# A change to a kernel

A Trainium2 kernel in raw Bass. Each change is traced through the code before it is run; then its result is given, and at the end why.

## The inputs

From the reference program:

~~~python
kernel_name = 'mk_prb_d1_jaxref_r4_d80e76'
~~~

The reference program's inputs, by name, type and shape:

~~~text
L0_attn_x: float32 [8, 1024, 256]
L0_attn_Wq: float32 [256, 512]
L0_attn_Wk: float32 [256, 512]
L0_attn_Wv: float32 [256, 256]
L0_attn_Wo: float32 [256, 256]
L0_attn_lambda_q1: float32 [16]
L0_attn_lambda_k1: float32 [16]
L0_attn_lambda_q2: float32 [16]
L0_attn_lambda_k2: float32 [16]
L0_attn_gamma: float32 [256]
L0_attn_beta: float32 [256]
L0_ffn_q_node_w: float32 [15, 256]
L0_ffn_q_node_b: float32 [15]
L0_ffn_q_w1: float32 [16, 256, 64]
L0_ffn_q_b1: float32 [16, 64]
L0_ffn_q_w2: float32 [16, 64, 256]
L0_ffn_q_b2: float32 [16, 256]
L0_ffn_k_node_w: float32 [15, 256]
L0_ffn_k_node_b: float32 [15]
L0_ffn_k_w1: float32 [16, 256, 64]
L0_ffn_k_b1: float32 [16, 64]
L0_ffn_k_w2: float32 [16, 64, 256]
L0_ffn_k_b2: float32 [16, 256]
L0_ffn_v_node_w: float32 [15, 256]
L0_ffn_v_node_b: float32 [15]
L0_ffn_v_w1: float32 [16, 256, 64]
L0_ffn_v_b1: float32 [16, 64]
L0_ffn_v_w2: float32 [16, 64, 256]
L0_ffn_v_b2: float32 [16, 256]
~~~

## The kernel

This version passes the check below. Parts that the changes do not touch are left out, as marked.

~~~python
import math
from contextlib import ExitStack
import numpy as np
import concourse.bass as bass
from concourse import mybir
F32 = mybir.dt.float32
BF16 = mybir.dt.bfloat16
F32R = mybir.dt.float32r
F16 = mybir.dt.float16
I32 = mybir.dt.int32
ALU = mybir.AluOpType
ACT = mybir.ActivationFunctionType
AX = mybir.AxisListType
P = 128
BATCH, SEQ, DIM = 8, 1024, 256
KC = DIM // P
TT = SEQ // P
CH = 512
# ... lines 19 to 22 left out
HEADS, HD = 16, 16
PARTS = 4
SETS = BATCH * HEADS // 2
PER_BATCH = SETS // BATCH
TILES = PER_BATCH // 2
# ... lines 28 to 31 left out
KS = TERMS * HD
# ... lines 33 to 46 left out
SCALE = HD ** -0.5
# ... lines 48 to 115 left out
def load_parts(eng, scratch, dst, n, a, done):
    t, half = n // 2, n % 2
    for i, part in enumerate((TERM_Q, TERM_K)[a]):
        for h in range(2):
            at = 64 * half + 32 * h
            src = scratch["split"][t, a, part, at:at + 32, :]
            row = HALF * h + HD * i
            eng.dma_start(dst[row:row + HD, a], src.rearrange("(m d) t -> d m t", d=HD)).then_inc(done, 16)
# ... lines 124 to 128 left out
def route_stage(nc, ctx, ps, x, w, scratch, exp_scale, rows):
# ... lines 130 to 189 left out
    dchain, pchain = sem("dchain"), sem("pchain")
# ... lines 191 to 220 left out
    def pair(b, u):
        return b * (QK_UNITS // NCH) + u // NCH
    with nc.Block() as block:
        @block.sync
        def _(sp):
# ... lines 226 to 244 left out
            for b in range(BATCH):
# ... lines 246 to 251 left out
                for u in range(NCH - 1, QK_UNITS, NCH):
                    wait_unit(sp, dve_read, "qk", b, u)
                    t, a = u // NCH // 2, u // NCH % 2
                    n = pair(b, u) % SPLIT_RING
                    nc.sync.dma_start(scratch["split"][b * TILES + t, a].rearrange("s p t -> p s t"), parts[:, n]
                                      ).then_inc(parts_out[n], 16)
                    if pair(b, u) < FILLS:
                        fill(pair(b, u))
# ... lines 260 to 415 left out
        def _(act):
# ... lines 417 to 423 left out
            def read_qk(b, u):
                t, a, cols = u // NCH // 2, u // NCH % 2, slice(u % NCH * CH, (u % NCH + 1) * CH)
                p = pair(b, u)
# ... lines 427 to 452 left out
        def _(pool):
            LINKS = 4
            def inverse_std(b):
                at, done = b % 2, LINKS * b
                pool.wait_ge(var_ready, b + 1)
                nc.gpsimd.tensor_tensor(rstd[:, at], var[:, at], power, ALU.pow).then_inc(pchain, 1)
                pool.wait_ge(pchain, done + 1)
                nc.gpsimd.tensor_tensor(tmp, rstd[:, at], rstd[:, at], ALU.mult).then_inc(pchain, 1)
                pool.wait_ge(pchain, done + 2)
                nc.gpsimd.tensor_tensor(tmp, tmp, var[:, at], ALU.mult).then_inc(pchain, 1)
                pool.wait_ge(pchain, done + 3)
                nc.gpsimd.tensor_scalar(tmp, tmp, -0.5, 1.5, ALU.mult, ALU.add).then_inc(pchain, 1)
                pool.wait_ge(pchain, done + 4)
# ... lines 466 to 479 left out
        def _(dve):
# ... lines 481 to 507 left out
            def qk_low(b, u):
                t, a, cols = u // NCH // 2, u // NCH % 2, slice(u % NCH * CH, (u % NCH + 1) * CH)
                n = pair(b, u) % SPLIT_RING
# ... lines 511 to 809 left out
def mix_stage(nc, ctx, ps, w, scratch, out, leaf, start):
# ... lines 811 to 814 left out
    prob = ar.take(2, SEQ)
# ... lines 816 to 832 left out
    for b in range(BATCH):
        for t in range(TT):
            V_USES += [("prob", b, 2 * t), ("prob", b, 2 * t + 1)]
# ... lines 836 to 841 left out
    with nc.Block() as block:
# ... lines 843 to 868 left out
        def _(pe):
# ... lines 870 to 893 left out
            def turn_prob(b, t):
                pe.wait_ge(a_used, a_at(b, t) + 2)
                for h in range(2):
                    bank = take_v(v_at["prob", b, 2 * t + h])
                    for q in range(4):
                        kt = 4 * h + q
                        last = nc.tensor.transpose(bank[:, q * P:(q + 1) * P], prob[:, t % 2, kt * P:(kt + 1) * P], ident)
                    last.then_inc(v_full, 1)
            def values(b, t):
                pe.wait_ge(v_used, v_at["prob", b, 2 * t + 1] + 1)
# ... lines 904 to 927 left out
        def _(act):
# ... lines 929 to 937 left out
            for b in range(BATCH):
                for t in range(TT):
# ... lines 940 to 942 left out
                    if n >= 2:
                        act.wait_ge(v_used, v_at["prob", (n - 2) // TT, 2 * ((n - 2) % TT) + 1] + 1)
                    bk = a_at(b, t) % 4 * CH
                    nc.scalar.activation(prob[:, t % 2, :], ps[:, bk:bk + SEQ], ACT.Exp, scale=FFN_SCALE,
# ... lines 947 to 951 left out
        def _(dve):
# ... lines 953 to 962 left out
            def turned_prob(b, t):
                for h in range(2):
                    k = v_at["prob", b, 2 * t + h]
# ... lines 966 to 991 left out
def attention_stage(nc, ctx, base, ps, w, scratch, out, exp_scale, leaf, first):
# ... lines 993 to 995 left out
    vaug = ar.take(2, TT, HEADS, 32)
    vrows = ar.take(TT, DIM)
    prob = ar.take(2, PARTS, CH)
# ... lines 999 to 1001 left out
    osum = ar.take(NCH, 4, PARTS, HD + 1)
    linv = ar.take(NCH, 4, PARTS)
    lres, minus_one = ar.take(4, PARTS), ar.take(4, PARTS)
    omul = ar.take(4, PARTS, HD)
    oset = ar.take(TT, DIM)
# ... lines 1007 to 1013 left out
    lam_in = ar.take(4, HD)
    lam_prod = ar.take(HD)
# ... lines 1016 to 1030 left out
    score_full, exp_done = sem("score_full"), sem("exp_done")
    value_done, value_copied = sem("value_done"), sem("value_copied")
    nmax_ready, mparts_ready, shift_in = sem("nmax_ready"), sem("mparts_ready"), sem("shift_in")
    oset_ready = sem("oset_ready")
    zeros_ready, vaug_ready, sign_ready = (
        sem("zeros_ready"), sem("vaug_ready"), sem("sign_ready"))
    dchain, pchain, mchain, ochain = (
        sem("dchain"), sem("pchain"), sem("mchain"), sem("ochain"))
    score = ps[:, 0:4 * CH].rearrange("p (a b) -> p a b", a=PARTS)
    value_bank = ps[:, 4 * CH:5 * CH]
    aux_bank = [ps[:, (5 + n) * CH:(6 + n) * CH] for n in range(AUX)]
    aux_half = [a.bitcast(F16) for a in aux_bank]
    SCORES = 2 * STEPS * PER_BATCH
    VALUES = STEPS * PER_BATCH
    def extras(s, step, tail):
# ... lines 1046 to 1048 left out
        if step == SHIFT_STEP and not (tail and s == PER_BATCH - 1):
# ... lines 1050 to 1057 left out
    def rows(s, step, tail):
        target, first = row_target(s, step)
        return [] if tail and target >= PER_BATCH else [("max", first + n) for n in range(4)]
# ... lines 1061 to 1063 left out
    def all_uses(tail):
        return [(s, step, one) for s in range(PER_BATCH) for step in range(STEPS) for one in uses(s, step, tail)]
# ... lines 1066 to 1068 left out
    LAST = BATCH - 1
# ... lines 1070 to 1091 left out
    with nc.Block() as block:
        @block.sync
        def _(sp):
# ... lines 1095 to 1113 left out
            consts.load(nc.sync, w, consts_in)
            load_set(2)
            wait_read(sp, PROLOGUE.index(("shift", 0, 0)))
            place_shift(0)
            def load_rows(b):
                nc.sync.dma_start(token_rows, scratch["xn"][b]).then_inc(rows_in, 16)
                nc.sync.dma_start(token_places, scratch["posi"][b]).then_inc(rows_in, 16)
            load_rows(0)
            def store_group(i, h, group):
                sp.wait_ge(groups[h].y_ready, i + 2)
                groups[h].store(nc.sync, out, group)
            def body(i, tail):
                batch = (i + LAST) % BATCH
                for s in range(PER_BATCH):
                    n = i * PER_BATCH + s
                    sp.wait_ge(score_full, 2 * STEPS * n + 1)
                    if n + 3 < SETS:
                        load_set(n + 3)
                    if s == 0:
                        for h in range(2):
                            sp.wait_ge(groups[h].y_ready, i + 1)
                            groups[h].load(nc.sync, w["x"], 2 * batch + h)
                    if s == 1 and not tail:
                        sp.wait_ge(v_made, TT * (i + 1))
                        load_v(i + 1)
                    if n + 1 < SETS:
                        wait_read(sp, place(i, s, SHIFT_STEP, "shift", 0))
                        place_shift((n + 1) % RING)
                    if s == 2 and tail:
                        leaf.load_weights(nc.sync, w, scratch)
                    if s in (2, 3):
                        store_group(i, s - 2, 2 * batch + s - 2)
                    if s == PER_BATCH - 1 and not tail:
                        sp.wait_ge(scattered, (i + 1) * (16 * TT * NFFF))
                        load_rows(i + 1)
            for i in range(BATCH):
                body(i, i == LAST)
            sp.wait_ge(scattered, BATCH * (16 * TT * NFFF))
            for g in range(leaf.SLOTS):
                leaf.load_rows(nc.sync, scratch, g)
            for h in range(2):
                sp.wait_ge(groups[h].y_ready, BATCH + 1)
                groups[h].load(nc.sync, w["x"], 2 * LAST + h)
            for h in range(2):
                store_group(BATCH, h, 2 * LAST + h)
            for h in range(2):
                sp.wait_ge(groups[h].stored, 16 * (BATCH + 1) + 1)
        @block.tensor
        def _(pe):
            def turn_shift(n, bank):
                pe.wait_ge(mparts_ready, n + 1)
                for qt in range(TT):
                    last = nc.tensor.transpose(aux_half[bank][0:2 * PARTS, qt * P:(qt + 1) * P],
                                               mparts[:, qt].rearrange("p a b -> p (a b)"), identh)
                last.then_inc(extra_full, 1)
            def turn_o(c, n, bank):
                pe.wait_ge(value_copied, n + 2)
                for q in range(4):
                    last = nc.tensor.transpose(aux_bank[bank][:, q * P:(q + 1) * P], osb[:, c, q * P:(q + 1) * P],
                                               ident)
                last.then_inc(extra_full, 1)
            def turn_group(i, h, q, bank):
                if q == 0:
                    pe.wait_ge(oset_ready, i * (2 * PER_BATCH) + (2 + h))
                groups[h].turn(nc, aux_bank[bank], oset, 4 * h + 2 * q, ident).then_inc(extra_full, 1)
            def scores(i, s, step, m):
                c, kt = step // TT, step % TT
                g = 2 * (STEPS * s + step)
                if step == 0 and m == 0:
                    pe.wait_ge(shift_in, (i * PER_BATCH + (s + 1)) * 64)
                pe.wait_ge(exp_done, i * SCORES + (g + m + 1))
                for h in (1, 0):
                    at = slice(HALF * h, HALF * h + KM)
                    last = nc.tensor.matmul(score[:, 2 * m + h, :], ring[s % RING][at, 1, m, kt * P:(kt + 1) * P],
                                            ring[s % RING][at, 0, m, c * CH:(c + 1) * CH], start=True, stop=True)
                last.then_inc(score_full, 1)
            def values(i, s, step):
                c, kt = step // TT, step % TT
                pe.wait_ge(exp_done, i * SCORES + (2 * (STEPS * s + step) + 2 + 2))
                if kt == 0:
# ... lines 1194 to 1200 stand in the diff
                                            tile_position=(0, 32 * j))
                last.then_inc(value_done, 1)
            for k, (kind, n, number) in enumerate(PROLOGUE):
                wait_free(pe, k)
                pe.wait_ge(consts_in, 16 * (2 + 2 * RING + 3))
                turn_shift(n, k % AUX)
# ... lines 1207 to 1213 stand in the diff
                wait_free(pe, k)
                if kind == "shift":
                    turn_shift(i * PER_BATCH + (s + 1), bank)
                elif kind == "o":
                    turn_o(number, i * (2 * PER_BATCH) + (2 * s + (0 if number else 1)), bank)
                elif kind in ("turn0", "turn1"):
                    turn_group(i, int(kind[-1]), number, bank)
                elif kind in ("out0", "out1"):
                    h = int(kind[-1])
                    wait_read(pe, place(i, *GROUP_PLACES[f"turn{h}"][number // 2], f"turn{h}", number // 2))
                    groups[h].project(nc, aux_bank[bank], number).then_inc(extra_full, 1)
                else:
                    target = row_target(s, step)[0]
                    if number == 0:
                        pe.wait_ge(slot_in[target % RING], 16 * LOADS * ((i * PER_BATCH + target) // RING + 1))
                    row_scores(nc, aux_bank[bank], ring[target % RING], number).then_inc(rows_full, 1)
            def body(i, tail):
                k = START[i]
                for s in range(PER_BATCH):
                    for step in range(STEPS):
                        todo = uses(s, step, tail)
                        early = 2 if rows(s, step, tail) else 0
                        scores(i, s, step, 0)
                        if early:
                            use(i, k, s, step, *todo[0])
                        scores(i, s, step, 1)
                        if early:
                            use(i, k + 1, s, step, *todo[1])
                        if step > 0:
                            values(i, s, step - 1)
                        elif s > 0:
                            values(i, s - 1, STEPS - 1)
                        else:
                            values(i, -1, STEPS - 1)
                        for n in range(early, len(todo)):
                            use(i, k + n, s, step, *todo[n])
                        k += len(todo)
            for i in range(BATCH):
                body(i, i == LAST)
            values(LAST, PER_BATCH - 1, STEPS - 1)
            for n, (kind, number) in enumerate(EPILOGUE):
                k = START[BATCH] + n
                wait_free(pe, k)
                if kind == "o":
                    turn_o(1, BATCH * 2 * PER_BATCH, k % AUX)
                elif kind in ("turn0", "turn1"):
                    turn_group(BATCH, int(kind[-1]), number, k % AUX)
                else:
                    h = int(kind[-1])
                    wait_read(pe, START[BATCH] + EPILOGUE.index((f"turn{h}", number // 2)))
                    groups[h].project(nc, aux_bank[k % AUX], number).then_inc(extra_full, 1)
        @block.scalar
        def _(act):
            def copy_values(i, s, c):
                act.wait_ge(value_done, i * VALUES + (STEPS * s + TT * (c + 1) + 2))
                nc.scalar.activation(osb[:, c, :], value_bank, ACT.Copy).then_inc(value_copied, 1)
            def read_shift(n, bank):
                if n > 0:
                    act.wait_ge(shift_in, n * 64)
                nc.scalar.activation(mrow[0:2 * PARTS, :], aux_half[bank][0:2 * PARTS, :], ACT.Copy).then_inc(bank_used[bank], 1)
            def read_o(c, n, bank):
                act.wait_ge(oset_ready, n + 1)
                src = aux_bank[bank].rearrange("p (q j d) -> p q j d", q=4, j=PARTS)
                nc.scalar.activation(osum[:, c], src[:, :, :, 0:HD + 1], ACT.Copy).then_inc(bank_used[bank], 1)
            def read_group(i, kind, number, bank):
                h = int(kind[-1])
                if kind[:-1] == "turn":
                    groups[h].read_turned(nc, aux_bank[bank], number).then_inc(bank_used[bank], 1)
                else:
                    if number == 0:
                        act.wait_ge(groups[h].stored, i * 16 + 1)
                    groups[h].read_projected(nc, aux_bank[bank], number).then_inc(bank_used[bank], 1)
            act.wait_ge(lam_dots, 1)
            nc.scalar.activation(lam_exp, lam_dot, ACT.Exp).then_inc(lam_exps, 1)
            act.wait_ge(extra_full, 1)
            read_shift(0, PROLOGUE.index(("shift", 0, 0)) % AUX)
            def read(i, s, kind, number, bank):
                if kind == "shift":
                    read_shift(i * PER_BATCH + (s + 1), bank)
                elif kind == "o":
                    read_o(number, i * (2 * PER_BATCH) + (2 * s + (0 if number else 1)), bank)
                else:
                    read_group(i, kind, number, bank)
            def body(i, tail):
                k = START[i]
                for s in range(PER_BATCH):
                    for step in range(STEPS):
                        g = STEPS * s + step
                        act.wait_ge(value_done, i * VALUES + (g + 1))
                        for h in range(2):
                            act.wait_ge(score_full, i * SCORES + (2 * g + h + 2))
                            nc.scalar.activation(prob[:, step % 2, 2 * h:2 * h + 2, :], score[:, 2 * h:2 * h + 2, :],
                                                 ACT.Exp, scale=exp_scale[:, s % 2, s // 2:s // 2 + 1]
                                                 ).then_inc(exp_done, 1)
                        if step == TT:
                            copy_values(i, s, 0)
                        if step == 0:
                            copy_values(i, s - 1, 1)
                        for kind, number in uses(s, step, tail):
                            if not is_row(kind):
                                act.wait_ge(extra_full, extras_before(k) + 1)
                                read(i, s, kind, number, k % AUX)
                            k += 1
            for i in range(BATCH):
                body(i, i == LAST)
            copy_values(LAST, PER_BATCH - 1, 1)
            for n, (kind, number) in enumerate(EPILOGUE):
                k = START[BATCH] + n
                act.wait_ge(extra_full, extras_before(k) + 1)
                if kind == "o":
                    read_o(1, BATCH * 2 * PER_BATCH, k % AUX)
                else:
                    read_group(BATCH, kind, number, k % AUX)
        @block.gpsimd
        def _(pool):
            def split_max(n):
                pool.wait_ge(nmax_ready, n + 1)
                neg = mparts.rearrange("p t j s -> p s j t")
                zero = zeros.rearrange("p (j t) -> p j t", j=PARTS)
                nc.gpsimd.tensor_tensor(mrest, nmax, unit, ALU.mult).then_inc(mchain, 1)
                pool.wait_ge(mchain, n * 2 + 1)
                nc.gpsimd.tensor_tensor(neg[:, 0], mrest, zero, ALU.add).then_inc(mchain, 1)
                pool.wait_ge(mchain, n * 2 + 2)
                nc.gpsimd.tensor_tensor(neg[:, 1], mrest, neg[:, 0], ALU.subtract).then_inc(mparts_ready, 1)
            def join_maps(n, s, c):
                total, done = osum[:, c, :, :, HD], n * 6
                nc.gpsimd.tensor_tensor(linv[:, c], total, minus_one, ALU.pow).then_inc(ochain, 1)
                pool.wait_ge(ochain, done + 1)
                nc.gpsimd.tensor_tensor(lres, linv[:, c], total, ALU.mult).then_inc(ochain, 1)
                pool.wait_ge(ochain, done + 2)
                nc.gpsimd.tensor_scalar(lres, lres, -1.0, 2.0, ALU.mult, ALU.add).then_inc(ochain, 1)
                pool.wait_ge(ochain, done + 3)
                nc.gpsimd.tensor_tensor(linv[:, c], linv[:, c], lres, ALU.mult).then_inc(ochain, 1)
                pool.wait_ge(ochain, done + 4)
                nc.gpsimd.tensor_tensor(linv[:, c], linv[:, c], sign, ALU.mult).then_inc(ochain, 1)
                pool.wait_ge(ochain, done + 5)
                nc.gpsimd.tensor_tensor(omul, osum[:, c, :, :, 0:HD],
                                        linv[:, c].unsqueeze(3).to_broadcast([P, 4, PARTS, HD]), ALU.mult
                                        ).then_inc(ochain, 1)
                pool.wait_ge(ochain, done + 6)
                maps = omul.rearrange("p q (m h) d -> p q m h d", m=2)
                dst = oset[:, 4 * c:4 * c + 4, 32 * s:32 * s + 32].rearrange("p q (h d) -> p q h d", h=2)
                nc.gpsimd.tensor_tensor(dst, maps[:, :, 0], maps[:, :, 1], ALU.add).then_inc(oset_ready, 1)
            def scatter(t, f):
                nc.gpsimd.indirect_dma_start(scratch["sorted_x"], bass.IndirectOffsetOnAxis(ap=token_places[:, t, f:f + 1], axis=0),
                                             token_rows[:, t], None).then_inc(scattered, 16)
            def make_v(b):
                pool.wait_ge(v_in, 16 * (b + 1))
# ... lines 1362 to 1375 stand in the diff
                for s in range(PER_BATCH):
                    n = i * PER_BATCH + s
                    if s == 1:
                        pool.wait_ge(extra_full, extras_before(group_end(i, 1, "turn")) + 1)
                    wait_read(pool, place(i, s, 5, "o", 1))
                    join_maps(2 * n, (s - 1) % PER_BATCH, 1)
                    if n + 1 < SETS:
                        if n > 0:
                            wait_read(pool, place(*divmod(n - 1, PER_BATCH), SHIFT_STEP, "shift", 0))
                        split_max(n + 1)
                    if s == 0:
                        pool.wait_ge(extra_full, extras_before(group_end(i, 0, "turn")) + 1)
                    wait_read(pool, place(i, s, 11, "o", 0))
                    join_maps(2 * n + 1, s, 0)
                    if s in (1, 2):
                        groups[s - 1].inverse_std(nc, pool, i)
                        groups[s - 1].finish(nc, pool, nc.gpsimd, i)
                    if s == 3 and not tail:
                        pool.wait_ge(value_done, i * VALUES + 2)
                        make_v(i + 1)
                    each = TT * NFFF // 6
                    if 1 <= s <= 6:
                        if s == 1:
                            pool.wait_ge(rows_in, i * 32 + 32)
                        for m in range(each * (s - 1), each * s):
                            scatter(m // NFFF, m % NFFF)
            for i in range(BATCH):
                body(i, i == LAST)
            wait_read(pool, START[BATCH] + EPILOGUE.index(("o", 1)))
            join_maps(BATCH * 2 * PER_BATCH, PER_BATCH - 1, 1)
            for h in range(2):
                groups[h].inverse_std(nc, pool, BATCH)
        @block.vector
        def _(dve):
            link = Chain(dve, dchain)
            for n in range(AUX):
                nc.vector.memset(linv[:, 0, n], 0.0).then_inc(bank_used[n], 1)
            nc.vector.memset(lam[:, 0:1], 0.0).then_inc(value_done, 1)
            nc.vector.memset(linv[:, 1], 0.0).then_inc(value_copied, 1)
            nc.vector.memset(nmax, 0.0).then_inc(score_full, 1)
            nc.vector.memset(unit, 1.0 / SHIFT_UNIT)
            nc.vector.memset(zeros, 0.0).then_inc(zeros_ready, 1)
            for h in range(2):
                nc.vector.memset(groups[h].var, 0.0).then_inc(groups[h].y_ready, 1)
                nc.vector.memset(groups[h].power, -0.5).then_inc(groups[h].stored, 1)
            nc.vector.memset(minus_one, -1.0)
            link(nc.vector.memset(sign, 0.0))
            for j in (0, 1):
                ins = nc.vector.memset(sign[:, :, j], 1.0)
            link(ins)
            def lam_products():
                dve.wait_ge(lam_loaded, 64)
                for n in range(2):
                    link(nc.vector.tensor_tensor(lam_prod, lam_in[:, 2 * n], lam_in[:, 2 * n + 1], ALU.mult))
                    ins = nc.vector.tensor_reduce(lam_dot[:, n:n + 1], lam_prod, AX.X, ALU.add)
                    if n == 0:
                        link(ins)
                ins.then_inc(lam_dots, 1)
            def lam_signs():
                dve.wait_ge(lam_exps, 1)
                link(nc.vector.tensor_tensor(lam, lam_exp[:, 0:1], lam_exp[:, 1:2], ALU.subtract))
                link(nc.vector.tensor_scalar(lam, lam, LAMBDA_INIT, -1.0, ALU.add, ALU.mult))
                for j in (2, 3):
                    ins = nc.vector.tensor_scalar(sign[:, :, j], sign[:, :, j], lam, None, ALU.add)
                ins.then_inc(sign_ready, 1)
            def read_max(odd, number, bank):
                h, m, qt, c = row_place(number)
                nc.vector.tensor_reduce(halfmax[:, odd, 2 * m + h, qt, c:c + 1], aux_bank[bank], AX.X, ALU.max
                                        ).then_inc(bank_used[bank], 1)
            def join_max(odd, n):
# ... lines 1446 to 1451 stand in the diff
                k = START[i]
                for s in range(PER_BATCH):
                    for step in range(STEPS):
                        for kind, number in uses(s, step, tail):
                            if is_row(kind):
                                dve.wait_ge(rows_full, rows_before[k] + 1)
                                target = row_target(s, step)[0]
                                read_max(target % 2, number, k % AUX)
                                if number == MAXIMA - 1:
                                    wait_read(dve, k)
                                    join_max(target % 2, i * PER_BATCH + target)
                            k += 1
                        for h in range(2):
                            if (s, step) == (1, 1 if h == 0 else 14):
                                wait_read(dve, group_end(i, h, "out"))
                                groups[h].stats(nc, link)
            for i in range(BATCH):
                body(i, i == LAST)
            for h in range(2):
                wait_read(dve, START[BATCH] + EPILOGUE.index((f"out{h}", 3)))
                groups[h].stats(nc, link)
            for h in range(2):
                groups[h].finish(nc, dve, nc.vector, BATCH)
class GroupConsts:
    def __init__(self, ar):
        self.wo = ar.take(KC, DIM)
        self.gamma = ar.take(DIM)
        self.beta = ar.take(DIM)
    def load(self, sp, w, done):
        sp.dma_start(self.wo, w["wo"]).then_inc(done, 16)
        sp.dma_start(self.gamma, w["gamma"].partition_broadcast(P)).then_inc(done, 16)
        sp.dma_start(self.beta, w["beta"].partition_broadcast(P)).then_inc(done, 16)
class OutputGroup:
    G = 4
    LINKS = 2
    POOL_LINKS = 9
    def __init__(self, nc, ctx, ar, consts, prefix):
        G = self.G
        self.consts = consts
        self.sum_in = ar.take(G, DIM)
        self.oT = ar.take(G, KC, P)
        self.y = ar.take(G, DIM)
        self.bn = ar.take(G, 6)
        self.mv = ar.take(G, 2)
        self.var, self.power, self.rstd, self.tmp = ar.take(G), ar.take(G), ar.take(G), ar.take(G)
        def sem(name):
            return ctx.enter_context(nc.semaphore(prefix + name))
        self.sum_ready, self.stored = sem("sum_ready"), sem("stored")
        self.var_ready = sem("var_ready")
        self.pchain, self.y_ready = sem("group_pchain"), sem("y_ready")
    def tokens(self, a, g):
        return a.rearrange("b (h t p) d -> (b h) p t d", p=P, t=self.G)[g]
    def load(self, sp, x, g):
        sp.dma_start(self.sum_in, self.tokens(x, g)).then_inc(self.sum_ready, 16)
    def store(self, sp, out, g):
        sp.dma_start(self.tokens(out, g), self.y).then_inc(self.stored, 16)
    def turn(self, nc, bank, oset, tt, ident):
        for n in range(2 * KC):
            kc = n % KC
            last = nc.tensor.transpose(bank[:, n * P:(n + 1) * P], oset[:, tt + n // KC, kc * P:(kc + 1) * P], ident)
        return last
    def project(self, nc, bank, q):
        for kc in range(KC):
            last = nc.tensor.matmul(bank[:, 0:DIM], self.oT[:, q, kc], self.consts.wo[:, kc],
                                    start=kc == 0, stop=kc == KC - 1)
        return last
    def read_turned(self, nc, bank, q):
        return nc.scalar.activation(self.oT[:, 2 * q:2 * q + 2].rearrange("p q a b -> p (q a b)"), bank, ACT.Copy)
    def read_projected(self, nc, bank, q):
        return nc.scalar.activation(self.y[:, q], bank[:, 0:DIM], ACT.Copy)
    def stats(self, nc, link):
        for q in range(self.G):
            ins = nc.vector.bn_stats(self.bn[:, q], self.y[:, q])
        link(ins)
        for q in range(self.G):
            ins = nc.vector.bn_aggr(self.mv[:, q], self.bn[:, q])
        link(ins)
        nc.vector.tensor_scalar(self.var, self.mv[:, :, 1], LN_EPS, None, ALU.add).then_inc(self.var_ready, 1)
    def inverse_std(self, nc, pool, n):
        done = n * self.POOL_LINKS
        pool.wait_ge(self.var_ready, n + 1)
        nc.gpsimd.tensor_tensor(self.rstd, self.var, self.power, ALU.pow).then_inc(self.pchain, 1)
        pool.wait_ge(self.pchain, done + 1)
        nc.gpsimd.tensor_tensor(self.tmp, self.rstd, self.rstd, ALU.mult).then_inc(self.pchain, 1)
        pool.wait_ge(self.pchain, done + 2)
        nc.gpsimd.tensor_tensor(self.tmp, self.tmp, self.var, ALU.mult).then_inc(self.pchain, 1)
        pool.wait_ge(self.pchain, done + 3)
        nc.gpsimd.tensor_scalar(self.tmp, self.tmp, -0.5, 1.5, ALU.mult, ALU.add).then_inc(self.pchain, 1)
        pool.wait_ge(self.pchain, done + 4)
        nc.gpsimd.tensor_tensor(self.rstd, self.rstd, self.tmp, ALU.mult).then_inc(self.pchain, 1)
    def finish(self, nc, eng, ops, n):
        done = n * self.POOL_LINKS
        wide = [P, self.G, DIM]
        eng.wait_ge(self.pchain, done + 5)
        ops.tensor_tensor(self.y, self.y, self.mv[:, :, 0:1].to_broadcast(wide), ALU.subtract).then_inc(self.pchain, 1)
        eng.wait_ge(self.pchain, done + 6)
        ops.tensor_tensor(self.y, self.y, self.rstd.unsqueeze(2).to_broadcast(wide), ALU.mult).then_inc(self.pchain, 1)
        eng.wait_ge(self.pchain, done + 7)
        ops.tensor_tensor(self.y, self.y, self.consts.gamma.unsqueeze(1).to_broadcast(wide), ALU.mult).then_inc(self.pchain, 1)
        eng.wait_ge(self.pchain, done + 8)
        ops.tensor_tensor(self.y, self.y, self.consts.beta.unsqueeze(1).to_broadcast(wide), ALU.add).then_inc(self.pchain, 1)
        eng.wait_ge(self.pchain, done + 9)
# ... lines 1554 to 1589 left out
def build(nc, args):
    with ExitStack() as ctx:
# ... lines 1592 to 1601 left out
        ps = ctx.enter_context(nc.psum_tensor("psum", [P, 8 * CH], F32))
# ... lines 1603 to 1609 left out
                base = inner.enter_context(nc.sbuf_tensor("arena", [P, ATTENTION_WORDS], F32))
# ... lines 1611 to 1666 left out
~~~

## The check

Each version is built for the chip and then run in the instruction-level simulator with its race detector on. The run must end, and the outputs must be finite and agree with the reference within bounds. A version can fail by a data race, a semaphore race, a deadlock, NaN or inf, wrong values, a read of memory that it has not written, or a refusal by the build. The simulator fills memory that was never written with NaN and refuses most reads of bytes that still belong to an earlier tile. The race detector takes semaphore waits and drains, with what follows from them, as order. Queue order serves between TensorE's matmuls and transposes, except in the row-tile case below; on another engine it does not order a compute instruction's write after an earlier compute instruction's read, whatever the distance. It also counts as data races, when nothing orders them, two engines on one PSUM bank and 32-partition quadrant, reads included; two matmuls from different row tiles of one tiling mode into one bank and quadrant; and two Pool instructions in which different Q7 cores both read or both write the same 16 partitions, the cores being counted from each operand's start partition. A wait on an engine's compute instruction covers its earlier compute instructions. Most reads of SBUF or PSUM bytes last written under another tensor's name are refused, padding included.

## Change 1, to the kernel above

~~~diff
--- before.py
+++ after.py
@@ -1194,7 +1194,7 @@
                     pe.wait_ge(value_copied, i * (2 * PER_BATCH) + (2 * s + c + 2))
                 if s == 0 and step == 0:
                     pe.wait_ge(v_made, TT * (i + 1))
-                batch, pair = (i, s) if s >= 0 else (max(i - 1, 0), s % PER_BATCH)
+                batch, pair = (i, s) if s >= 0 else (i - 1, s % PER_BATCH)
                 for j in range(PARTS):
                     last = nc.tensor.matmul(value_bank[32 * j:32 * j + 32, :], vaug[:, batch % 2, kt, 2 * pair + j % 2, :],
                                             prob[:, step % 2, j, :], start=kt == 0, stop=kt == TT - 1,
@@ -1207,7 +1207,7 @@
             pe.wait_ge(vaug_ready, 1)
             pe.wait_ge(exp_done, 2)
             for j in range(PARTS):
-                nc.tensor.matmul(value_bank[32 * j:32 * j + 32, :], vaug[:, 0, TT - 1, j, :], prob[:, 1, j, :],
+                nc.tensor.matmul(value_bank[32 * j:32 * j + 32, :], vaug[:, 1, TT - 1, j, :], prob[:, 1, j, :],
                                  start=True, stop=False, tile_position=(0, 32 * j))
             def use(i, k, s, step, kind, number):
                 bank = k % AUX
@@ -1362,14 +1362,13 @@
                 for t in range(TT):
                     nc.gpsimd.tensor_copy(vaug[:, b % 2, t, :, 0:HD], vrows[:, t].rearrange("p (h d) -> p h d", h=HEADS)
                                           ).then_inc(v_made, 1)
-            nc.gpsimd.memset(vaug, 0.0).then_inc(pchain, 1)
-            nc.gpsimd.memset(prob, 1.0).then_inc(exp_done, 2)
-            nc.gpsimd.memset(oset, 0.0).then_inc(oset_ready, 2)
+            pool.wait_ge(zeros_ready, 1)
+            split_max(0)
+            nc.gpsimd.memset(vaug[:, 1, TT - 1], 0.0).then_inc(pchain, 1)
             pool.wait_ge(pchain, 1)
-            nc.gpsimd.memset(vaug[:, :, :, :, HD:HD + 1], 1.0).then_inc(vaug_ready, 1)
-            pool.wait_ge(zeros_ready, 1)
+            nc.gpsimd.memset(vaug.rearrange("p a t h d -> p (a t h) d")[:, :, HD + 1:32], 0.0)
+            nc.gpsimd.memset(vaug.rearrange("p a t h d -> p (a t h) d")[:, :, HD:HD + 1], 1.0).then_inc(vaug_ready, 1)
             make_v(0)
-            split_max(0)
             pool.wait_ge(sign_ready, 1)
             wait_read(pool, PROLOGUE.index(("shift", 0, 0)))
             def body(i, tail):
@@ -1446,6 +1445,8 @@
                 dve.wait_ge(mparts_ready, n)
                 nc.vector.tensor_reduce(nmax, halfmax[:, odd], AX.X, ALU.max, negate=True).then_inc(nmax_ready, 1)
             join_max(0, 0)
+            nc.vector.memset(prob, 1.0).then_inc(exp_done, 2)
+            nc.vector.memset(oset, 0.0).then_inc(oset_ready, 2)
             lam_products()
             lam_signs()
             def body(i, tail):
~~~

### Trace

1. Hunks in diff order.
 - `values`: `max(i - 1, 0)` becomes `i - 1`, which picks the half of `vaug` read for s = -1.
 - The prologue matmuls into `value_bank` read `vaug[:, 1, TT - 1, j, :]` instead of half 0.
 - Pool prologue: `split_max(0)` goes first, after `zeros_ready`. The whole `vaug` memset becomes a memset of `vaug[:, 1, TT - 1]`, a strip memset of columns 17 to 31 and the column of ones. The memsets of `prob` and `oset` leave Pool.
 - DVE: after `join_max(0, 0)` it memsets `prob` (`exp_done` +2) and `oset` (`oset_ready` +2).

2. The index in `values`. SETS = 8 * 16 // 2 = 64, so PER_BATCH = 8. For i = 0, s = -1, step = 15: c = 1, kt = 7, batch = -1, and -1 % 2 = 1 in Python; pair = -1 % 8 = 7. The read is `vaug[:, 1, 7, 14 + j % 2, :]`. For i = 1 and i = 7 the batches are 0 and 6, as `max` gave. Only i = 0 changes.

3. Are all 32 columns of that read written? `vaug[:, 1, TT - 1]` is set to 0 over 16 heads by 32 columns, then column 16 to 1. The prologue reads heads 0 to 3 of the same t = 7, and PE stands behind `pe.wait_ge(vaug_ready, 1)`. That increment is on the last of the three memsets, and a wait on an engine's compute instruction covers its earlier compute instructions, the strip memset without a semaphore included. Both new reads are covered.

4. The rest of `vaug`. Half 0, columns 0 to 15: `make_v(0)` writes every t and head, and `values(0, 0, 0)` waits `v_made >= 8`. Half 1, t = 0 to 6, columns 0 to 15: `make_v(1)` writes them, and `values(1, 0, 0)` waits `v_made >= 16`. Columns 16 to 31 of both halves come from the two strided memsets. No column lacks a writer.

5. Overlapping writes on Pool. Without a wait, could the memset of `vaug[:, 1, 7]` collide with the strip? The Trainium skill's GPSIMD page says that consecutive Pool instructions are not a barrier between cores; here `.then_inc(pchain, 1)` and `pool.wait_ge(pchain, 1)` stand between them. The strip, the ones and `make_v` columns (17:32, 16, 0:16) are disjoint. All operands start at partition 0, so each core keeps its own 16 partitions.

6. Operand form. `vaug` is taken as (2, 8, 16, 32), so `(a t h)` merges 256 rows of step 32; the slices are [P, 256, 15] and [P, 256, 1], memsets into SBUF. The DVE memsets of `prob` and `oset` are SBUF too. Nothing in these is outside the engines' rules.

7. `split_max(0)` used to follow `make_v(0)` on Pool, and PE's `turn_shift` waits `mparts_ready >= 1`. That once ordered the prologue reads of half 0 after `make_v(0)`. The order is gone: does PE now read while `make_v(0)` writes? The prologue and `values(0, -1, 15)` read half 1, while `make_v(0)` writes half 0 (`b % 2`). The first PE read of half 0 is `values(0, 0, 0)`, behind `v_made >= 8`. The move and the changed half fit each other.

8. The new opposite hazard: `make_v(1)` writes half 1, including t = 7, at i = 0, s = 3, behind `value_done >= 0 * VALUES + 2`. DVE's memset of `lam` gives 1; the second comes from the last matmul of `values(0, -1, 15)`, issued after the prologue matmuls, whose completion covers them. At i = 1 Pool waits VALUES + 2 before writing half 0, which is reached only once `values(1, -1, 15)`, the last reader of batch 0, is done. The reuse of each half has its wait.

9. Inputs of the moved `split_max(0)`. `nmax` comes with `nmax_ready >= 1` from `join_max(0, 0)`, `unit` and `zeros` with `zeros_ready`, whose memset follows that of `unit`. DVE waits `mparts_ready >= 0` there, so it does not wait on Pool. `mchain` still counts 1, 2 for n = 0. The next `split_max(1)` rewrites `mparts` only after the prologue's `wait_read(pool, ...)`, so PE and ACT are through with set 0's transpose. No cycle arises: `turn_shift(0)` gets `mparts_ready` sooner than before, and `make_v(0)` waits only for `v_in`, whose load stands in lines left out.

10. `prob`, now written by DVE. PE waits `exp_done >= 2` before the prologue reads; one +2 supplies it. Can ACT's first Exp write `prob[:, 0]` before the memset? It waits `score_full >= 2`: DVE's early memset gives 1, `scores(0, 0, 0, 0)` the other, and that PE instruction follows `exp_done >= 2`. The chain DVE, PE, ACT orders it, so ACT's increments of `exp_done` also follow DVE's. For `prob[:, 1]` ACT waits `value_done >= 2`, so PE has read the ones.

11. `oset`, formerly all Pool. The first `join_maps(0, 7, 1)` writes `oset[:, 4:8, 224:256]` from Pool; what orders it after the DVE memset? `pool.wait_ge(sign_ready, 1)`: `sign_ready` is raised in `lam_signs`, issued on DVE after the `oset` memset, so its wait covers that memset. This also orders Pool's increments of `oset_ready` after the +2. ACT's `read_o` thresholds run 1, 2, 3: the first two are met by the +2, the third by the first `join_maps`. `turn_group(0, 0, ...)` waits for 2, h = 1 for 3. The counts stand as before, each met by one ordered set of increments.

12. DVE neighbours. The two memsets sit between the reduce into `nmax` and `lam_products`; they share no bytes with either, and `link` counts only its own increments. ACT's `lam_dots` wait is merely delayed.

13. Values. The dummy set gives 128 ones twice, so a total of 256 and zero sums; `ALU.pow` with -1 is finite. It reaches only the dummy group of i = 0, stored at batch 7's rows, which `store_group(BATCH, h, 2 * LAST + h)` writes again at the end. An all-zero head input keeps the inverse standard deviation finite through `LN_EPS`. Real sets use unchanged indices.

14. Weighing. No fault was found. The riskiest new access is Pool's first `oset` write against DVE's memset, closed by `pool.wait_ge(sign_ready, 1)`; next is PE's read of half 1 against `make_v(1)`, closed by `value_done >= 2`. The remaining doubt lies in the lines left out, such as the `v_in` load and `wait_read`. The forecast is that the version passes.

Verdict before the run: it passes the check (chance of passing: 88 in 100).

### Result

The version passed the check. It also gave the right result on a Trainium2 chip.

## Why change 1 passed

A near version failed with a data race:

~~~text
RaceCondition: Single-core race (core 0)
READ(arena) without proper synchronization with prior op WRITE(arena) which is Pool instruction #116, but this READ is only synchronized with Pool instructions through #108.
Prior Instruction I-32736 :  PL TensorCopy out=[dt.float32@arena_set+7680:[[35000, 128], [32, 16], [1, 16]]] in=[dt.float32@arena_set+14080:[[35000, 128], [1, 256]]]  update:S[a_v_made]++1
[cut]
~~~

From that version to this one:

~~~diff
--- before.py
+++ after.py
@@ -1195,5 +1195,5 @@
                 if s == 0 and step == 0:
                     pe.wait_ge(v_made, TT * (i + 1))
-                batch, pair = (i, s) if s >= 0 else (max(i - 1, 0), s % PER_BATCH)
+                batch, pair = (i, s) if s >= 0 else (i - 1, s % PER_BATCH)
                 for j in range(PARTS):
                     last = nc.tensor.matmul(value_bank[32 * j:32 * j + 32, :], vaug[:, batch % 2, kt, 2 * pair + j % 2, :],
@@ -1208,5 +1208,5 @@
             pe.wait_ge(exp_done, 2)
             for j in range(PARTS):
-                nc.tensor.matmul(value_bank[32 * j:32 * j + 32, :], vaug[:, 0, TT - 1, j, :], prob[:, 1, j, :],
+                nc.tensor.matmul(value_bank[32 * j:32 * j + 32, :], vaug[:, 1, TT - 1, j, :], prob[:, 1, j, :],
                                  start=True, stop=False, tile_position=(0, 32 * j))
             def use(i, k, s, step, kind, number):
@@ -1365,5 +1365,5 @@
             pool.wait_ge(zeros_ready, 1)
             split_max(0)
-            nc.gpsimd.memset(vaug[:, 0, TT - 1], 0.0).then_inc(pchain, 1)
+            nc.gpsimd.memset(vaug[:, 1, TT - 1], 0.0).then_inc(pchain, 1)
             pool.wait_ge(pchain, 1)
             nc.gpsimd.memset(vaug.rearrange("p a t h d -> p (a t h) d")[:, :, HD + 1:32], 0.0)
~~~

The easiest place to break was the move of `split_max(0)` ahead of `make_v(0)`. Before the change, PE's `turn_shift` wait on `mparts_ready` also put its dummy matmuls after `make_v(0)`; that protected the reads of half 0. The move removes this order, and `vaug_ready` is raised before `make_v(0)`.

The new `vaug[:, 1, TT - 1, j, :]` and `i - 1` keep it right: both dummy reads take half 1 (-1 % 2 = 1), while `make_v(0)` writes half 0. The first read of half 0 waits `v_made` >= 8. `make_v(1)` waits `value_done` >= 2, which follows the dummy reads.

The near version kept half 0 in those lines. Its message names a Pool TensorCopy that updates `a_v_made`, Pool instruction #116, with the read covered only through #108: eight copies short. With `vaug` and `vrows` adjacent, offsets 7680 and 14080 fit only half 0, t = 7. The reader is cut off; likely it is the dummy matmul, or `values(0, -1, 15)`.

The deciding rule, from the check and the message: a cross-engine read needs a wait that covers the write. The architecture page agrees that engines synchronize only through semaphores.

The trace in hindsight. Step 7 decided it: it found the order lost with the moved `split_max(0)` and saw that the changed half replaces it; step 8 closed the reverse hazard. Recounted: -1 % 2 = 1; `value_done` stands at VALUES + 1 after the first body, so VALUES + 2 does follow `values(1, -1, 15)`; 128 ones twice give 256; `oset_ready` reaches 3 with the first `join_maps`. 

Step 9 rested on `wait_read` and the `v_in` load, step 12 on `Chain`, and step 2 on STEPS = 16, all left out. The pass, in the simulator and on the chip, settles those doubts for this version's run.

To carry over. When a producer is moved earlier on its queue, list the readers that its semaphore also held behind the work it has now overtaken, and check that each has another wait or reads other bytes.
